# A change to a kernel

A Trainium2 kernel in raw Bass. Each change is traced through the code before it is run; then its result is given, and at the end why.

## The inputs

From the reference program:

~~~python
kernel_name = 'mk_prb_d1_jaxref_r4_f2e13b'
~~~

The reference program's inputs, by name, type and shape:

~~~text
L0_attn_x: float32 [16, 512, 256]
L0_attn_w_qkv: float32 [768, 256]
L0_attn_w_out: float32 [256, 256]
L0_ffn_wqkv: float32 [2, 256, 1536]
L0_ffn_q_scale: float32 [2, 64]
L0_ffn_k_scale: float32 [2, 64]
L0_ffn_wo: float32 [2, 512, 256]
L0_ffn_ln_g: float32 [2, 256]
L0_ffn_ln_b: float32 [2, 256]
L0_ffn_w1: float32 [2, 256, 1364]
L0_ffn_b1: float32 [2, 1364]
L0_ffn_w2: float32 [2, 682, 256]
L0_ffn_b2: float32 [2, 256]
~~~

## The kernel

This version passes the check below. Parts that the changes do not touch are left out, as marked.

~~~python
from contextlib import ExitStack
import numpy as np
import concourse.bass as bass
from concourse import mybir
ALU = mybir.AluOpType
ACT = mybir.ActivationFunctionType
AX = mybir.AxisListType
F32, F16, BF16, I32 = mybir.dt.float32, mybir.dt.float16, mybir.dt.bfloat16, mybir.dt.int32
P = 128
WSCALE = 1024.0
KBOOST = 32.0
EPS = 1e-5
# ... lines 13 to 15 left out
class Signal:
    def __init__(self, sem, name, per):
        self.sem, self.name, self.per, self.seen = sem, name, per, {}
    def up(self, I, n=1):
        self.seen[I.id] = self.seen.get(I.id, 0) + n
        return self.sem, n
    def at(self, I, n):
        return self.sem, I.b * self.per + (n + 1)
    def now(self, I):
        return self.at(I, self.seen[I.id])
    def before(self, I, k):
        return self.sem, (I.b - (k - 1)) * self.per + 1
class Inst:
    def __init__(self, id, par, add, first=False):
        self.id, self.par, self.add, self.first, self.b = id, par, add, first, None
# ... lines 31 to 36 left out
        self.tile, fills, frees = {}, dict.fromkeys(slots, 0), dict.fromkeys(slots, 0)
# ... lines 38 to 109 left out
class Walk:
    def __init__(self, phase, eng, name, batches_per_outer=0):
        self.ph, self.eng, self.name, self.bpo = phase, eng, name, batches_per_outer
    def run(self, steps, layer=None):
        for sec in self.ph.sections:
            if sec.loop:
                with self.eng.Fori(sec.loop[0], sec.loop[1]) as i:
                    self.body(sec, steps, i, layer)
            else:
                self.body(sec, steps, None, layer)
# ... lines 120 to 138 left out
    def is_full(self, *key):
        s, fills, _, _ = self.ph.plan.tile[(self.sec.name, self.I.id) + key]
        return At((self.ph.full[s], self._count(s, fills, 0) + 2), fills)
    def is_free(self, *key):
        s, _, frees, _ = self.ph.plan.tile[(self.sec.name, self.I.id) + key]
        return At((self.ph.free[s], self._count(s, frees, 1) + 1), frees)
    def is_drained(self, *key):
        s, _, frees, n_free = self.ph.plan.tile[(self.sec.name, self.I.id) + key]
        return At((self.ph.free[s], self._count(s, frees + n_free, 1) + 1), frees + n_free)
# ... lines 148 to 153 left out
    def fills(self, *key):
        return self.ph.full[self.slot(*key)], 1
    def frees(self, *key):
        return self.ph.free[self.slot(*key)], 1
    def slot(self, *key):
        return self.ph.plan.tile[(self.sec.name, self.I.id) + key][0]
# ... lines 160 to 173 left out
def xpos_tables(T, Dh, window, q_scale):
# ... lines 175 to 181 left out
    scale = base[None, :] ** power[:, None]
    scale = np.concatenate([scale, scale], -1)
# ... lines 184 to 197 left out
def full_attention_phase(nc, counts, x, w_qkv, w_out, out, attn_res):
    B, T, D = x.shape
    NT, NC = T // P, D // P
    H = 16
    DH = D // H
# ... lines 203 to 207 left out
    HB = DH // 2
    KR = 3 * DH
    S = P // 2
# ... lines 211 to 239 left out
    def a(name, par, add, first=False):
        return Inst(name, par, add, first)
    sections = [
# ... lines 243 to 245 left out
        Section("pairs", joined(woven(order, B=a("B_even", 0, lambda i: i * 2), T=a("T_odd", 1, lambda i: i * 2 - 1),
                                      A=a("A_odd", 1, lambda i: i * 2 + 1)),
                                woven(order, B=a("B_odd", 1, lambda i: i * 2 + 1), T=a("T_even", 0, lambda i: i * 2),
                                      A=a("A_even", 0, lambda i: i * 2 + 2))), loop=(1, B // 2 - 1)),
        Section("end", joined(woven(order, B=a("B_14", 0, lambda i: last - 1), T=a("T_13", 1, lambda i: last - 2),
                                    A=a("A_15", 1, lambda i: last)),
# ... lines 252 to 269 left out
    with ExitStack() as ctx:
        def sb(name, shape, dt):
            return ctx.enter_context(nc.sbuf_tensor("m_" + name, shape, dt))
        ph = Phase(nc, ctx, "m", counts, pools, sections, tiles_of)
        psum = {s: ctx.enter_context(nc.psum_tensor("m_" + s, [P, 1024], F32)) for s in pools["pair"]}
# ... lines 275 to 286 left out
        hi, lo = [[sb(f"{n}{r}", [P, 2, T], F16) for r in range(2)] for n in ("hi", "lo")]
        QT, KT = [[sb(f"{n}{p}", [P, NP2, T], F16) for p in range(2)] for n in ("QT", "KT")]
# ... lines 289 to 291 left out
        OT = [sb(f"OT{r}", [P, T], F32) for r in range(2)]
# ... lines 293 to 318 left out
        def _(pe):
# ... lines 320 to 324 left out
            def xt(I):
# ... lines 326 to 341 left out
            def pv(I):
# ... lines 343 to 408 left out
        def _(act):
# ... lines 410 to 417 left out
            def xt(I):
# ... lines 419 to 421 left out
            def pv(I):
# ... lines 423 to 459 left out
        def _(dve):
# ... lines 461 to 465 left out
            dve.scalar_tensor_tensor(wq_l[:, :, D:3 * D], stage_q[:, :, D:3 * D], WSCALE, wq_h[:, :, D:3 * D],
                                     ALU.mult, ALU.subtract).then_inc(w_lo, 1)
            dve.wait_ge(w_hi, 3)
            dve.scalar_tensor_tensor(wo_l[:], stage_o, WSCALE, wo_h[:], ALU.mult, ALU.subtract).then_inc(w_lo, 1)
            dve.wait_ge(w_lo, 3)
            for m in KT:
                for e in range(2):
                    dve.memset(m[e * S + S // 2:(e + 1) * S, :, :], 1.0).then_inc(const_done, 1)
# ... lines 474 to 490 left out
            def ln_apply(I, link):
                dve.wait_ge(*rstd_ready.at(I, 1))
                if not I.first:
                    dve.wait_ge(*xn_stored.before(I, 1))
                for t in range(NT):
                    dve.tensor_scalar(xn[:, t, :], xin[:, t, :], mv[:, t, 0:1], rstd[:, t:t + 1],
                                      ALU.subtract, ALU.mult).then_inc(*xn_ready.up(I))
            def xt(I):
                dve.wait_ge(*xT_h_ready.at(I, 1))
                dve.tensor_tensor(xT_l[:].rearrange("p c t -> p (c t)"), psum[w.slot("XT")][:, :],
                                  xT_h[:].rearrange("p c t -> p (c t)"), ALU.subtract)\
                    .then_inc(*w.frees("XT"))
            def pq(I, i):
                dve.wait_ge(*w.is_full("PQ", i))
                if not I.first:
                    dve.wait_ge(*lo_ready.before(I, 1))
                ps = psum[w.slot("PQ", i)][:, :].rearrange("p (s t) -> p s t", s=2)
                dve.tensor_tensor(rc[i][:], ps, cos_t[:].unsqueeze(1).to_broadcast([P, 2, T]), ALU.mult)
                dve.tensor_tensor(rs[i][:], ps[:, ::-1, :], sin_t[:], ALU.mult).then_inc(*w.frees("PQ", i))
            def m1(I, h, u):
                dve.wait_ge(*w.is_full("M1", h, u))
                pr, t = h // 2, 2 * (h % 2) + u
                dve.tensor_reduce(negm[:, t, pr // 2, :, pr % 2], psum[w.slot("M1", h, u)][:, :].rearrange("p (a k) -> p a k", a=2),
                                  AX.X, ALU.max, negate=True).then_inc(*w.frees("M1", h, u))
            def mo(I, g):
                dve.wait_ge(*w.is_full("MO", g))
                ps = psum[w.slot("MO", g)][:, 0:T].rearrange("p (a v) -> p a v", v=VW)
                ready = rden_late if g >= NG_EARLY else rden_early
                dve.reciprocal(rden[:], ps[:, :, DH]).then_inc(*ready.up(I))
                dve.wait_ge(*ready.now(I))
                dve.tensor_tensor(on[:, :, g * HG * DH:(g + 1) * HG * DH].rearrange("p t (j d) -> p t j d", j=HG),
                                  ps[:, :, 0:DH].rearrange("p (t j) d -> p t j d", j=HG),
                                  rden[:].rearrange("p (t j) -> p t j", j=HG).unsqueeze(3).to_broadcast([P, NT, HG, DH]),
                                  ALU.mult).then_inc(*w.frees("MO", g))
            def mt(I):
                dve.wait_ge(*oT_h_ready.at(I, 1))
                dve.tensor_tensor(oT_l[:].rearrange("p c t -> p (c t)"), psum[w.slot("MT")][:, :],
                                  oT_h[:].rearrange("p c t -> p (c t)"), ALU.subtract)\
                    .then_inc(*w.frees("MT"))
            def mp(I):
                dve.wait_ge(*w.is_full("MP"))
                dve.wait_ge(*res_stored.at(I, 0))
                dve.wait_ge(*xr_loaded.at(I, 16))
                dve.scalar_tensor_tensor(res[:].rearrange("p t d -> p (t d)"), psum[w.slot("MP")][:, :], 1 / WSCALE,
                                         xr[:].rearrange("p t d -> p (t d)"), ALU.mult, ALU.add)\
                    .then_inc(*w.frees("MP"))
# ... lines 537 to 539 left out
        def _(pool):
# ... lines 541 to 547 left out
            def ln(I, part):
# ... lines 549 to 554 left out
                if not I.first:
                    pool.wait_ge(*xn_ready.before(I, 1))
# ... lines 557 to 562 left out
                pool.tensor_tensor(rstd[:], rstd[:], tmp[:], ALU.mult).then_inc(*rstd_ready.up(I))
            def pq(I, i):
                pool.wait_ge(*w.is_drained("PQ", i))
                pool.tensor_tensor(rc[i][:], rc[i][:], rs[i][:], ALU.add).then_inc(*summed.up(I))
            def sp_(I, i):
                pool.wait_ge(*hi_ready.at(I, i + 1))
                pool.tensor_tensor(lo[i][:], rc[i][:], hi[i][:], ALU.subtract).then_inc(*lo_ready.up(I))
            w.run({"LN": ln, "PQ": pq, "SP": sp_})
        @block.sync
        def _(sp):
# ... lines 573 to 581 left out
            def stack(I, k):
                i, pair = divmod(k, 4)
                dst, order_ = ((QT, (hi, lo, hi)), (KT, (hi, hi, lo)))[i]
# ... lines 585 to 588 left out
                for part, src in enumerate(order_):
                    r0 = e * S + part * DH + half * HB
                    sp.dma_start(dst[I.par][r0:r0 + HB, :, :], src[i][e * S:(e + 1) * S, half, :]).then_inc(*stacked.up(I, 16))
# ... lines 592 to 601 left out
            def mmax(I, g):
                hold(w.is_drained("MM", g))
# ... lines 604 to 606 left out
            def mp(I):
                hold(w.is_drained("MP"))
# ... lines 609 to 615 left out
def layers_phase(nc, counts, wqkv, q_scale, k_scale, wo, ln_g, ln_b, w1, b1, w2, b2, out, attn_res):
    B, T, D = out.shape
    L = wqkv.shape[0]
    NT, NC = T // P, D // P
    W = P
    INNER = wo.shape[1]
    H = 8
    DH = INNER // H
    NP_ = H // 2
    HID = w2.shape[1]
    NF = -(-HID // P)
    TAIL = HID - (NF - 1) * P
    NK = 2 * (NT - 1) * W + W
    G32 = 32
    HALF = P // 2
    base_cos, base_sin = xpos_tables(T, DH, W, 8.0)
# ... lines 632 to 634 left out
    last_only[L - 1] = 1.0
    last_only_d = nc.inline_tensor(last_only, name="last_only").ap()
    order = {
        "PE": """C.V,0 C.V,1 C.V,2 C.V,3 A.XT C.ST,0 A.QK,0 C.ST,1 A.QK,1 C.ST,2 A.QK,2 C.ST,3 A.QK,3 F.W1,0 F.W1,1 C.L1,0 C.L1,1
# ... lines 639 to 648 stand in the diff
        "SP": """F.W2,0 A.XT N.LX F.W2,1 F.W2,2 C.XR N.XH""",
    }
    a = lambda n, add: Inst(n, 0, add)
    prep = a("prep", lambda i: 0)
    sections = [
        Section("weights", {engine: [("WB", prep)] for engine in ENGINES}),
        Section("first", woven(order, A=a("A_first", lambda i: 0))),
        Section("second", woven(order, A=a("A_second", lambda i: 1), C=a("C_second", lambda i: 0))),
        Section("third", woven(order, A=a("A_third", lambda i: 2), C=a("C_third", lambda i: 1), N=a("N_third", lambda i: 0))),
        Section("rounds", woven(order, A=a("A", lambda i: i), C=a("C", lambda i: i - 1), N=a("N", lambda i: i - 2),
                                F=a("F", lambda i: i - 3)), loop=(3, B)),
# ... lines 660 to 664 left out
    def tiles_of(step):
        kind, I, *r = step
        return {
# ... lines 668 to 679 left out
            "W1": lambda: [(("W1", *r), "pair", 1)],
            "W2": lambda: [(("W2",), "pair", 1 if r[0] == 0 else None)],
        }.get(kind, lambda: [])()
    with ExitStack() as ctx:
        def sb(name, shape, dt):
            return ctx.enter_context(nc.sbuf_tensor("f_" + name, shape, dt))
        ph = Phase(nc, ctx, "f", counts, pools, sections, tiles_of, outer=L, slow={"QK": 2.5})
        psum = {s: ctx.enter_context(nc.psum_tensor("f_" + s, [P, 1024], F32)) for s in pools["pair"]}
# ... lines 688 to 693 stand in the diff
        b1_t, bias, b2_t = sb("b1", [P, 2, NF], F32), sb("bias", [P, 2, NF], F32), sb("b2", [P, D], F32)
        is_last = sb("is_last", [P, 1], F32)
        ident, identb, identf = sb("ident", [P, P], F16), sb("identb", [P, P], BF16), sb("identf", [P, P], F32)
        masks, mask0, sel = sb("masks", [P, 2, P], BF16), sb("mask0", [P, 2, P], BF16), sb("sel", [P, H, P], BF16)
# ... lines 698 to 713 stand in the diff
        stats, mv = sb("stats", [P, NT, 2, 6], F32), sb("mv", [P, NT, 2], F32)
        var, rstd, tmp = sb("var", [P, NT], F32), sb("rstd", [P, NT], F32), sb("tmp", [P, NT], F32)
        xh = sb("xh", [P, NT, D], F32)
        xhT_h, xhT_l = sb("xhT_h", [P, NC, T], F16), sb("xhT_l", [P, NC, T], F16)
        G, hp_ = [[sb(f"{n}{r}", [P, T], F32) for r in range(k)] for n, k in (("G", 2), ("hp", 3))]
# ... lines 719 to 728 stand in the diff
        wq_loaded, w1_loaded, wo_loaded, tables_loaded = S("wq_loaded"), S("w1_loaded"), S("wo_loaded"), S("tables_loaded")
        w_hi, w_lo, w1_scaled, tables_done = S("w_hi"), S("w_lo"), S("w1_scaled"), S("tables_done")
        x_loaded, xT_h_ready, sq_ready, rn_link = S("x_loaded"), S("xT_h_ready"), S("sq_ready"), S("rn_link")
# ... lines 732 to 742 stand in the diff
        N_CONST, N_MASK = 7, 12
        out_v = out.rearrange("b (t p) d -> b p t d", p=P)
        res_v = attn_res.rearrange("b (t p) d -> b p t d", p=P)
        block = ctx.enter_context(nc.Block())
# ... lines 747 to 756 left out
        def hidden(g, f):
            return slice(g * HID + f * P, g * HID + f * P + rows(f))
        @block.tensor
        def _(pe):
# ... lines 761 to 763 left out
            def weight_bias(I):
                K = layer_inst(w.layer)
                pe.wait_ge(*w1_loaded.at(K, w1_loaded.per))
                pe.wait_ge(*w.is_free("WB"))
# ... lines 768 to 772 left out
                mm.then_inc(*w.fills("WB"))
                pe.wait_ge(*w_lo.at(K, 4))
                pe.wait_ge(*tables_done.at(K, 4))
            def to_columns(key, src, ready):
# ... lines 777 to 782 left out
                mm.then_inc(*w.fills(key))
            def xt(I):
                to_columns("XT", xs, x_loaded.at(I, 16))
            def qk(I, t):
                pe.wait_ge(*xT_ready.at(I, 1))
                pe.wait_ge(*w.is_free("QK", t))
                project("QK", t, (0, INNER))
            def project(key, t, cols):
# ... lines 791 to 796 left out
                mm.then_inc(*w.fills(key, t))
            def v_(I, t):
                pe.wait_ge(*xT_ready.at(I, 1))
                pe.wait_ge(*w.is_free("V", t))
                project("V", t, (2 * INNER,))
            def st(I, t):
                for key, ready, parts in (("STa", q_lo_ready, (qst, khh)), ("STb", stack_ready, (klt,))):
# ... lines 804 to 806 left out
                    for i, m in enumerate(parts):
                        for h in range(H if key == "STa" else NP_):
                            src = m[t][:, h, :] if key == "STa" else m[t][:, h * P:(h + 1) * P]
                            mm = pe.transpose(ps[:, (i * H + h) * P:(i * H + h + 1) * P], src, ident[:])
                    mm.then_inc(*w.fills(key, t))
            def l1(I, hp):
                w.wait(w.is_drained("STa", NT - 1), w.is_free("L1", 2 * hp))
                pe.wait_ge(*w.is_free("L1", 2 * hp + 1))
                tiles = [psum[w.slot("L1", 2 * hp + e)] for e in range(2)]
                for n in range(NT):
# ... lines 817 to 823 stand in the diff
                        half = slice(e * HALF, (e + 1) * HALF)
                        mm = pe.matmul(ps[:, (2 * n + lo) * W:2 * (n + 1) * W], QT[half, 2 * hp + e, n * W:(n + 1) * W],
                                       KH[half, 2 * hp + e, (n - 1 + lo) * W:(n + 1) * W], start=False, stop=True, skip_group_check=True)
                        if n == NT - 1:
                            mm.then_inc(*w.fills("L1", 2 * hp + e))
            def lm(I):
                pe.wait_ge(*negm_ready.at(I, 1))
                pe.wait_ge(*w.is_free("LM"))
# ... lines 832 to 834 left out
                mm.then_inc(*w.fills("LM"))
            def l2(I, hp):
                w.wait(w.is_drained("LM"), w.is_free("L2", 2 * hp))
                pe.wait_ge(*w.is_free("L2", 2 * hp + 1))
                def dst(e, j):
# ... lines 840 to 847 left out
                for e in range(2):
                    h = 2 * hp + e
                    for j in range(NT):
                        pe.matmul(dst(e, j), KH[:, h, j * W:(j + 1) * W], QT[:, h, q(j)], start=False, stop=False, skip_group_check=True)
                for j in range(NT):
                    for e in range(2):
                        half = slice(e * HALF, (e + 1) * HALF)
                        mm = pe.matmul(dst(e, j), KL[half, hp, j * W:(j + 1) * W], QT[half, 2 * hp + e, q(j)], start=False, stop=True,
                                       skip_group_check=True)
# ... lines 857 to 872 stand in the diff
                for c in (2 * half, 2 * half + 1):
                    for t in range(NT):
                        mm = pe.transpose(psum[w.slot("OT", half)][:, (c % 2) * T + t * P:(c % 2) * T + (t + 1) * P],
                                          on[:, t, c * P:(c + 1) * P], identf[:])
                mm.then_inc(*w.fills("OT", half))
            def to_rows(key, tiles, cs, n_k, parts, w_h, w_l):
                for t in tiles:
                    for c in cs:
                        for k, (a_, b_) in enumerate(((parts[0], w_h), (parts[0], w_l), (parts[1], w_h))):
                            mm = pe.matmul(psum[w.slot(key)][:, t * D:(t + 1) * D], a_[:, c, t * P:(t + 1) * P], b_[:, c, :],
                                           start=(c == 0 and k == 0 and t % 2 == 0), stop=(c == n_k - 1 and k == 2),
                                           skip_group_check=True)
                return mm
            def wo_(I, c):
                pe.wait_ge(*w.is_drained("OT", c // 2))
                if c == 0:
                    pe.wait_ge(*w.is_free("WO"))
                mm = to_rows("WO", range(NT), (c,), NP_, (oT_h, oT_l), wo_h, wo_l)
                if c == NP_ - 1:
                    mm.then_inc(*w.fills("WO"))
            def xh_(I):
                to_columns("XH", xh, xh_ready.at(I, 1))
# ... lines 895 to 900 stand in the diff
                            mm = pe.matmul(psum[w.slot("W1", f)][0:rows(f), g * T:(g + 1) * T], a_[:, c, hidden(g, f)], b_[:, c, :],
                                           start=(c == 0 and k == 0), stop=(c == NC - 1 and k == 2))
                mm.then_inc(*w.fills("W1", f))
            def w2_(I, part):
                if part == 0:
                    pe.wait_ge(*w.is_free("W2"))
                pe.wait_ge(*hl_ready.at(I, NF * (part + 1) // 3))
                mm = to_rows("W2", range(NT), range(NF * part // 3, NF * (part + 1) // 3), NF, (hT_h, hT_l), w2_h, w2_l)
                if part == 2:
                    mm.then_inc(*w.fills("W2"))
# ... lines 911 to 914 left out
        def _(act):
            w = Walk(ph, act, "ACT", B)
            act.wait_ge(const_done, N_CONST)
            def weight_hi(I):
                K = layer_inst(w.layer)
                act.wait_ge(*wq_loaded.at(K, wq_loaded.per))
                act.activation(wq_h[:], st_q, ACT.Copy, scale=WSCALE).then_inc(*w_hi.up(K))
                act.wait_ge(*wo_loaded.at(K, wo_loaded.per))
                act.activation(wo_h[:], st_o, ACT.Copy, scale=WSCALE).then_inc(*w_hi.up(K))
# ... lines 924 to 934 stand in the diff
            def qk(I, t):
                act.wait_ge(*w.is_full("QK", t))
                if t > 0:
                    act.wait_ge(*ss_ready.at(I, t))
                act.activation(sq[:], psum[w.slot("QK", t)][:, :], ACT.Square).then_inc(*sq_ready.up(I))
# ... lines 940 to 949 stand in the diff
                act.activation(q_hi(t), src[:, 0].rearrange("p (c e) d -> p c e d", e=2), ACT.Copy)
                act.activation(khh[t][:, :, :].rearrange("p h (s d) -> p h s d", s=2),
                               src[:, 1].unsqueeze(2).to_broadcast([P, H, 2, DH]), ACT.Copy).then_inc(*hi_ready.up(I))
            def st(I, t):
                act.wait_ge(*w.is_full("STa", t))
                act.activation(qkt[:, 0:2 * H, t * P:(t + 1) * P],
                               psum[w.slot("STa", t)][:, :].bitcast(F16).rearrange("p (h t) -> p h t", h=2 * H),
                               ACT.Copy).then_inc(*w.frees("STa", t))
                act.wait_ge(*w.is_full("STb", t))
                act.activation(KL[:, :, t * P:(t + 1) * P],
                               psum[w.slot("STb", t)][:, :].bitcast(F16)[:, 0:NP_ * P].rearrange("p (h t) -> p h t", h=NP_),
                               ACT.Copy).then_inc(*w.frees("STb", t))
            def lm(I):
# ... lines 963 to 974 stand in the diff
                    .then_inc(*oT_h_ready.up(I))
            def xh_(I):
                act.wait_ge(*w.is_full("XH"))
                act.activation(xhT_h[:].rearrange("p c t -> p (c t)"), psum[w.slot("XH")][:, :], ACT.Copy).then_inc(*xhT_h_ready.up(I))
# ... lines 979 to 985 stand in the diff
                act.wait_ge(*w.is_drained("W1", f))
                act.activation(hT_h[0:n, f, :], hp_[f % 3][0:n, :], ACT.Copy, scale=1 / WSCALE).then_inc(*hh_ready.up(I))
# ... lines 988 to 994 stand in the diff
            w = Walk(ph, dve, "DVE", B)
            dve.memset(mT[:], 0.0).then_inc(const_done, 1)
            dve.memset(negm4[:].rearrange("p t g h -> p (t g h)"), 0.0).then_inc(const_done, 1)
            dve.memset(vl[:, :, :, DH:DH + 1].rearrange("p t h o -> p (t h) o"), 1.0).then_inc(const_done, 1)
            dve.memset(x1s[:].rearrange("p t d -> p (t d)"), 0.0).then_inc(const_done, 1)
            for m in (xT_h, xT_l):
# ... lines 1001 to 1007 stand in the diff
            def weights(I):
                K = layer_inst(w.layer)
                dve.wait_ge(*w_hi.at(K, 1))
                dve.scalar_tensor_tensor(wq_l[:], st_q, WSCALE, wq_h[:], ALU.mult, ALU.subtract).then_inc(*w_lo.up(K))
                dve.wait_ge(*w_hi.at(K, 2))
                dve.scalar_tensor_tensor(wo_l[:], st_o, WSCALE, wo_h[:], ALU.mult, ALU.subtract).then_inc(*w_lo.up(K))
                dve.wait_ge(*w_hi.at(K, 3))
                dve.scalar_tensor_tensor(w2_l[:, 0:NF - 1, :], st_2[:, 0:NF - 1, :], WSCALE, w2_h[:, 0:NF - 1, :],
                                         ALU.mult, ALU.subtract)
                dve.scalar_tensor_tensor(w2_l[0:TAIL, NF - 1, :], st_2[0:TAIL, NF - 1, :], WSCALE, w2_h[0:TAIL, NF - 1, :],
                                         ALU.mult, ALU.subtract).then_inc(*w_lo.up(K))
                dve.wait_ge(*tables_loaded.at(K, tables_loaded.per))
                for i in range(2):
                    dve.tensor_tensor(cos_t[:, :, i, :], cos_t[:, :, i, :],
                                      qk_scale[:, i:i + 1, :].to_broadcast([P, NT, DH]), ALU.mult).then_inc(*tables_done.up(K))
                    dve.tensor_tensor(sin_t[:, :, i, :].rearrange("p t (s d) -> p t s d", s=2),
                                      sin_t[:, :, i, :].rearrange("p t (s d) -> p t s d", s=2),
                                      qk_scale[:, i, :].rearrange("p (s d) -> p s d", s=2)[:, ::-1, :].unsqueeze(1)
                                      .to_broadcast([P, NT, 2, DH // 2]), ALU.mult).then_inc(*tables_done.up(K))
                dve.wait_ge(*w1_loaded.at(K, w1_loaded.per))
                dve.wait_ge(*w.is_full("WB"))
                wb = psum[w.slot("WB")][:, 0:2 * NF].rearrange("p (g f) -> p g f", g=2)
                dve.tensor_tensor(bias[:, :, 0:NF - 1], wb[:, :, 0:NF - 1], b1_t[:, :, 0:NF - 1], ALU.add)
                dve.tensor_tensor(bias[0:TAIL, :, NF - 1], wb[0:TAIL, :, NF - 1], b1_t[0:TAIL, :, NF - 1], ALU.add)\
                    .then_inc(*w.frees("WB"))
                for c in range(NC):
                    dve.tensor_scalar(st_1[:, c, :], st_1[:, c, :], lng[:, c:c + 1], WSCALE, ALU.mult, ALU.mult)\
                        .then_inc(*w1_scaled.up(K))
                dve.wait_ge(*w1_scaled.at(K, NC))
# ... lines 1037 to 1042 stand in the diff
                dve.wait_ge(*xT_h_ready.at(I, 1))
                dve.tensor_tensor(xT_l[:, :, 1:T + 1], psum[w.slot("XT")][:, :].rearrange("p (c t) -> p c t", c=NC),
                                  xT_h[:, :, 1:T + 1], ALU.subtract).then_inc(*w.frees("XT"))
                dve.memset(mark_x[:], 0.0).then_inc(*xT_ready.up(I))
            def qk(I, t):
                ps = psum[w.slot("QK", t)]
                dve.wait_ge(*sq_ready.at(I, t + 1))
                dve.tensor_reduce(ss[:, t, :], sq[:].rearrange("p (h d) -> p h d", d=DH), AX.X, ALU.add).then_inc(*ss_ready.up(I))
                if t == 0:
                    dve.wait_ge(*q_lo_ready.before(I, 1))
# ... lines 1053 to 1067 stand in the diff
                    dve.wait_ge(*rn_link.now(I))
                def flat(m):
                    return m[:].rearrange("p t h -> p (t h)")
                dve.wait_ge(*ss_ready.at(I, NT))
                dve.wait_ge(*u_ready.before(I, 1))
                link(dve.tensor_scalar(flat(ss), flat(ss), (NORM_MIN * WSCALE) ** 2, None, ALU.max))
                rsqrt(dve, link, flat(ss), flat(rn), flat(rt))
                dve.memset(mark_v[:], 0.0).then_inc(*rn_ready.up(I))
            def sh(I, t):
                dve.wait_ge(*hi_ready.at(I, t + 1))
                dve.tensor_tensor(klt[t][:].rearrange("p (h d) -> p h d", h=H), u[t][:, INNER:].rearrange("p (h d) -> p h d", h=H),
                                  khh[t][:, :, 0:DH], ALU.subtract).then_inc(*stack_ready.up(I))
            def l1(I, hp):
                for h in (2 * hp, 2 * hp + 1):
                    dve.wait_ge(*w.is_full("L1", h))
                    dve.tensor_reduce(negm[:, :, h], psum[w.slot("L1", h)][:, :].rearrange("p (n k) -> p n k", n=NT),
                                      AX.X, ALU.max, negate=True).then_inc(*w.frees("L1", h))
            def lm(I):
                dve.wait_ge(*w.is_drained("L1", H - 1))
                dve.tensor_copy(negm4[:, :, :, 0:H], negm[:].unsqueeze(2).to_broadcast([P, NT, P // G32, H])).then_inc(*negm_ready.up(I))
            def pv(I, hp):
                dve.wait_ge(*w.is_full("PV", hp))
                ps = psum[w.slot("PV", hp)][:, :].rearrange("p (e r) -> p e r", e=2)[:, :, 0:NT * (DH + 1)]\
                    .rearrange("p e (t d) -> p e t d", t=NT)
                dve.reciprocal(rden[:, hp], ps[:, :, :, DH]).then_inc(*rden_ready.up(I))
                dve.wait_ge(*rden_ready.now(I))
                dve.tensor_tensor(on[:, :, hp * P:(hp + 1) * P].rearrange("p t (e d) -> p e t d", e=2), ps[:, :, :, 0:DH],
                                  rden[:, hp].unsqueeze(3).to_broadcast([P, 2, NT, DH]), ALU.mult).then_inc(*w.frees("PV", hp))
            def ot(I, half):
                dve.wait_ge(*oT_h_ready.at(I, half + 1))
                dve.tensor_tensor(oT_l[:, 2 * half:2 * half + 2, :].rearrange("p c t -> p (c t)"), psum[w.slot("OT", half)][:, :],
                                  oT_h[:, 2 * half:2 * half + 2, :].rearrange("p c t -> p (c t)"), ALU.subtract)\
                    .then_inc(*w.frees("OT", half))
            def wo_(I, c):
                if c < NP_ - 1:
                    return
                dve.wait_ge(*w.is_full("WO"))
                dve.wait_ge(*xr_loaded.at(I, 16))
                dve.wait_ge(*shifted.before(I, 1))
                dve.wait_ge(*xb_ready.before(I, 1))
                dve.scalar_tensor_tensor(x1[:].rearrange("p t d -> p (t d)"), psum[w.slot("WO")][:, :], 1 / WSCALE,
                                         xr[:].rearrange("p t d -> p (t d)"), ALU.mult, ALU.add).then_inc(*w.frees("WO"))
                dve.memset(mark_v[:], 0.0).then_inc(*x1_ready.up(I))
            def zb(I):
                dve.wait_ge(*xb_ready.at(I, 1))
                dve.wait_ge(*ar_loaded.at(I, 16))
                dve.scalar_tensor_tensor(xb[:].rearrange("p t d -> p (t d)"), ar[:].rearrange("p t d -> p (t d)"), is_last[:, 0:1],
                                         xb[:].rearrange("p t d -> p (t d)"), ALU.mult, ALU.add).then_inc(*z_ready.up(I))
            def ln(I):
# ... lines 1117 to 1119 left out
                dve.wait_ge(*z_ready.before(I, 1))
# ... lines 1121 to 1136 left out
            def xh_(I):
                dve.wait_ge(*xhT_h_ready.at(I, 1))
                dve.tensor_tensor(xhT_l[:].rearrange("p c t -> p (c t)"), psum[w.slot("XH")][:, :],
                                  xhT_h[:].rearrange("p c t -> p (c t)"), ALU.subtract).then_inc(*w.frees("XH"))
                dve.memset(mark_h[:], 0.0).then_inc(*xhT_ready.up(I))
            def w1_(I, f):
                n = rows(f)
# ... lines 1144 to 1150 stand in the diff
                    return
                dve.wait_ge(*w.is_full("W2"))
                dve.wait_ge(*z_ready.at(I, 1))
# ... lines 1154 to 1160 stand in the diff
            w = Walk(ph, pool, "POOL", B)
            mats = (ident, identb, identf, sel, masks, mask0)
            for m in mats:
                pool.memset(m[:], 0.0).then_inc(mask_zero, 1)
# ... lines 1165 to 1168 left out
            for n, g in enumerate(range(0, P, G32)):
                pool.wait_ge(mask_done, 3 + n)
                pool.affine_select(out=sel[:], in_=sel[:], compare_op=ALU.not_equal, fill=1.0, base=-g,
                                   pattern=[[-1, H], [0, P]], channel_multiplier=1).then_inc(mask_done, 1)
            pool.affine_select(out=masks[:, 0, :], in_=masks[:, 0, :], compare_op=ALU.is_ge, fill=MASKED, base=0,
                               pattern=[[1, P]], channel_multiplier=-1).then_inc(mask_done, 1)
            pool.memset(mask0[:, 0, :], MASKED).then_inc(mask_done, 1)
            for m in (masks, mask0):
                pool.affine_select(out=m[:, 1, :], in_=m[:, 1, :], compare_op=ALU.is_ge, fill=MASKED, base=0,
                                   pattern=[[-1, P]], channel_multiplier=1).then_inc(mask_done, 1)
# ... lines 1179 to 1185 stand in the diff
                pool.tensor_tensor(u[t][:].rearrange("p (h d) -> p h d", d=DH), u[t][:].rearrange("p (h d) -> p h d", d=DH),
                                   rn[:, t, :].unsqueeze(2).to_broadcast([P, 2 * H, DH]), ALU.mult).then_inc(*u_ready.up(I))
            def sq_(I, t):
                pool.wait_ge(*hi_ready.at(I, t + 1))
                pool.tensor_tensor(q_lo(t), u[t][:, 0:INNER].rearrange("p (c e d) -> p c e d", c=NP_, e=2),
                                   q_hi(t), ALU.subtract).then_inc(*q_lo_ready.up(I))
            def h1(I, f):
                n = rows(f)
                pool.wait_ge(*hs_ready.at(I, f + 1))
                pool.tensor_tensor(hT_l[0:n, f, :], hp_[f % 3][0:n, :], hT_h[0:n, f, :], ALU.subtract).then_inc(*hl_ready.up(I))
            def l2(I, hp):
# ... lines 1197 to 1204 stand in the diff
                                       pattern=[[0, NT - 1], [-1, W]], channel_multiplier=1).then_inc(*masked.up(I))
            def ls(I):
                pool.wait_ge(*x1_ready.at(I, 1))
                pool.wait_ge(*y_stored.at(I, 0))
                pool.tensor_tensor(xb[:], x1[:], b2_t[:].unsqueeze(1).to_broadcast([P, NT, D]), ALU.add).then_inc(*xb_ready.up(I))
            with pool.Fori(0, L) as layer:
                w.run({"QK": qk, "NM": nm, "SQ": sq_, "H1": h1, "L2": l2, "LS": ls}, layer)
        @block.sync
        def _(sp):
# ... lines 1214 to 1216 left out
            def weights(I):
# ... lines 1218 to 1223 left out
                def load(done, dst, src):
                    sp.dma_start(dst, src, allow_slow_non_contiguous=True).then_inc(*done.up(K, 16))
# ... lines 1226 to 1243 left out
            def xt(I):
# ... lines 1245 to 1257 left out
            def w2_(I, part):
                if part < 2:
                    return
                hold(w.is_drained("W2"))
# ... lines 1262 to 1276 left out
    at = np.arange(n).reshape(3, -1)
# ... lines 1278 to 1294 left out
~~~

## The check

Each version is built for the chip and then run in the instruction-level simulator with its race detector on. The run must end, and the outputs must be finite and agree with the reference within bounds. A version can fail by a data race, a semaphore race, a deadlock, NaN or inf, wrong values, a read of memory that it has not written, or a refusal by the build. The simulator fills memory that was never written with NaN and refuses most reads of bytes that still belong to an earlier tile. The race detector takes semaphore waits and drains, with what follows from them, as order. Queue order serves between TensorE's matmuls and transposes, except in the row-tile case below; on another engine it does not order a compute instruction's write after an earlier compute instruction's read, whatever the distance. It also counts as data races, when nothing orders them, two engines on one PSUM bank and 32-partition quadrant, reads included; two matmuls from different row tiles of one tiling mode into one bank and quadrant; and two Pool instructions in which different Q7 cores both read or both write the same 16 partitions, the cores being counted from each operand's start partition. A wait on an engine's compute instruction covers its earlier compute instructions. Most reads of SBUF or PSUM bytes last written under another tensor's name are refused, padding included.

## Change 1, to the kernel above

~~~diff
--- before.py
+++ after.py
@@ -639,10 +639,10 @@
                F.W1,2 C.L1,2 C.L1,3 F.W1,3 F.W1,4 F.W1,5 C.LM F.W2,0 C.L2,0 F.W2,1 F.W2,2 C.L2,1 C.PV,0 C.L2,2 C.L2,3 C.PV,1 C.PV,2
                C.OT,0 C.PV,3 N.XH C.OT,1 C.WO,0 C.WO,1 C.WO,2 C.WO,3""",
         "ACT": """C.V,0 C.V,1 C.V,2 C.V,3 A.XT C.ST,0 A.QK,0 C.ST,1 A.QK,1 C.ST,2 A.QK,2 C.ST,3 A.QK,3 F.W1,0 F.W1,1 F.H1,0 F.W1,2
-               F.H1,1 F.W1,3 F.H1,2 F.W1,4 F.H1,3 F.W1,5 C.LM F.H1,4 F.H1,5 A.HI,0 C.L2,0 C.L2,1 C.L2,2 C.L2,3 C.OT,0 A.HI,1 N.XH
+               F.H1,1 F.W1,3 F.H1,2 F.W1,4 F.H1,3 F.W1,5 C.LM F.H1,4 F.H1,5 A.HI,0 C.L2,0 C.PH,0 C.L2,1 C.PH,1 C.L2,2 C.PH,2 C.L2,3 C.PH,3 C.OT,0 A.HI,1 N.XH
                C.OT,1 A.HI,2 A.HI,3""",
-        "DVE": """A.XT A.QK,0 A.QK,1 A.QK,2 A.QK,3 F.W1,0 F.W1,1 C.L1,0 C.L1,1 F.W1,2 C.L1,2 C.L1,3 C.LM A.RN F.W1,3 F.W1,4 F.W1,5
-               F.W2,0 N.LN F.W2,1 F.W2,2 A.SH,0 C.PV,0 C.PV,1 C.PV,2 C.OT,0 C.PV,3 N.XH C.OT,1 C.WO,0 C.WO,1 C.WO,2 C.WO,3 A.SH,1
+        "DVE": """C.V,0 C.V,1 C.V,2 C.V,3 A.XT A.QK,0 A.QK,1 A.QK,2 A.QK,3 F.W1,0 F.W1,1 C.L1,0 C.L1,1 F.W1,2 C.L1,2 C.L1,3 C.LM A.RN F.W1,3 F.W1,4 F.W1,5
+               F.W2,0 C.PL,0 N.LN F.W2,1 F.W2,2 C.PL,1 A.SH,0 C.PV,0 C.PL,2 C.PL,3 C.PV,1 C.PV,2 C.OT,0 C.PV,3 N.XH C.OT,1 C.WO,0 C.WO,1 C.WO,2 C.WO,3 A.SH,1
                A.SH,2 N.ZB A.SH,3""",
         "POOL": """A.QK,0 A.QK,1 A.QK,2 A.QK,3 F.H1,0 F.H1,1 F.H1,2 A.NM,0 F.H1,3 F.H1,4 F.H1,5 A.SQ,0 C.L2,0 C.L2,1 A.NM,1 C.L2,2 C.L2,3
                N.LS A.SQ,1 A.NM,2 A.SQ,2 A.NM,3 A.SQ,3""",
@@ -688,6 +688,7 @@
         wq_h, wq_l = sb("wq_h", [P, NC, 3 * INNER], F16), sb("wq_l", [P, NC, 3 * INNER], F16)
         wo_h, wo_l = sb("wo_h", [P, NP_, D], F16), sb("wo_l", [P, NP_, D], F16)
         w1_h, w1_l = sb("w1_h", [P, NC, 2 * HID], F16), sb("w1_l", [P, NC, 2 * HID], F16)
+        wt_h, wt_l = [sb(n, [P, NC, HALF + TAIL], F16) for n in ("wt_h", "wt_l")]
         w2_h, w2_l = sb("w2_h", [P, NF, D], F16), sb("w2_l", [P, NF, D], F16)
         cos_t, sin_t = sb("cos", [P, NT, 2, DH], F32), sb("sin", [P, NT, 2, DH], F32)
         qk_scale, lng, lnb = sb("qk_scale", [P, 2, DH], F32), sb("lng", [P, NC], F32), sb("lnb", [P, NC], F32)
@@ -698,16 +699,17 @@
         xs = sb("xs", [P, NT, D], F32)
         xT_h, xT_l = sb("xT_h", [P, NC, T + 2], F16), sb("xT_l", [P, NC, T + 2], F16)
         u = [sb(f"u{t}", [P, 2 * INNER], F32) for t in range(NT)]
-        bt, sq = [sb(f"bt{r}", [P, 2 * INNER], F32) for r in range(2)], sb("sq", [P, 2 * INNER], F32)
+        bt, sq = sb("bt", [P, 2 * INNER], F32), sb("sq", [P, 2 * INNER], F32)
         ss, rn, rt = [sb(n, [P, NT, 2 * H], F32) for n in ("ss", "rn", "rt")]
         qst, khh = [[sb(f"{n}{t}", [P, H, 2 * DH], F16) for t in range(NT)] for n in ("qst", "khh")]
         klt = [sb(f"klt{t}", [P, INNER], F16) for t in range(NT)]
         qkt = sb("qkt", [P, 2 * H + NP_, T], F16)
         QT, KH, KL = qkt[:, 0:H], qkt[:, H:2 * H], qkt[:, 2 * H:]
-        vl = sb("vl", [P, NT, H, DH + 1], F32)
+        vl = sb("vl", [P, NT, H, 2 * DH + 1], F16)
         negm, negm4, mT = sb("negm", [P, NT, H], BF16), sb("negm4", [P, NT, P // G32, G32], BF16), sb("mT", [P, T], BF16)
-        Pall = sb("Pl", [P, 4, NK], F32)
-        Pl = [Pall[:, r, :] for r in range(4)]
+        Pl = [sb(f"Pl{r}", [P, NK], F32) for r in range(2)]
+        Pall = sb("Ph", [P, 4, 2, NK], F16)
+        Pp = [Pall[:, r] for r in range(4)]
         rden, on = sb("rden", [P, NP_, 2, NT], F32), sb("on", [P, NT, INNER], F32)
         oT_h, oT_l = sb("oT_h", [P, NP_, T], F16), sb("oT_l", [P, NP_, T], F16)
         x1, x1s, xb = sb("x1", [P, NT, D], F32), sb("x1s", [P, NT, D // 2], F32), sb("xb", [P, NT, D], F32)
@@ -719,10 +721,10 @@
         hT_h, hT_l = sb("hT_h", [P, NF, T], F16), sb("hT_l", [P, NF, T], F16)
         ar, xr = xh, sb("xr", [P, NT, D], F32)
         mark_v, mark_p = sb("mark_v", [1, 1], F32), sb("mark_p", [1, 1], F32)
-        mark_l, mark_a = sb("mark_l", [1, H], F32), sb("mark_a", [1, 1], F32)
+        mark_l = sb("mark_l", [1, H], F32)
         mark_x, mark_h = sb("mark_x", [1, 1], F32), sb("mark_h", [1, 1], F32)
         st_q = qkt[:].rearrange("p h t -> p (h t)").bitcast(F32)[:, 0:NC * 3 * INNER].rearrange("p (c n) -> p c n", c=NC)
-        st_1 = Pall[:].rearrange("p r k -> p (r k)")[:, 0:NC * 2 * HID].rearrange("p (c n) -> p c n", c=NC)
+        st_1 = Pall[:].rearrange("p r e k -> p (r e k)").bitcast(F32)[:, 0:NC * 2 * HID].rearrange("p (c n) -> p c n", c=NC)
         st_2 = hT_h[:].rearrange("p f t -> p (f t)").bitcast(F32).rearrange("p (f n) -> p f n", f=NF)
         st_o = u[0][:].rearrange("p (f n) -> p f n", f=NP_)
         S = ph.new_signal
@@ -732,11 +734,12 @@
         bt_used, u_ready, hi_ready, ss_ready, stack_ready = S("bt_used"), S("u_ready"), S("hi_ready"), S("ss_ready"), S("stack_ready")
         rden_ready, oT_h_ready = S("rden_ready"), S("oT_h_ready")
         negm_ready = S("negm_ready")
-        rn_ready, vl_ready = S("rn_ready"), S("vl_ready")
+        rn_ready = S("rn_ready")
         x1_ready, shifted, ar_loaded, xb_ready, z_ready = S("x1_ready"), S("shifted"), S("ar_loaded"), S("xb_ready"), S("z_ready")
         ln_link, xh_ready, xhT_h_ready = S("ln_link"), S("xh_ready"), S("xhT_h_ready")
         g_ready, hh_ready, hl_ready, y_stored = S("g_ready"), S("hh_ready"), S("hl_ready"), S("y_stored")
         q_lo_ready, hs_ready, masked = S("q_lo_ready"), S("hs_ready"), S("masked")
+        p_hi_ready, p_lo_ready, v_hi_ready = S("p_hi_ready"), S("p_lo_ready"), S("v_hi_ready")
         xT_ready, xhT_ready, xr_loaded = S("xT_ready"), S("xhT_ready"), S("xr_loaded")
         sp_held = ctx.enter_context(nc.semaphore("f_sp_held"))
         const_done, mask_zero, mask_done = [ctx.enter_context(nc.semaphore("f_" + n)) for n in ("const_done", "mask_zero", "mask_done")]
@@ -817,7 +820,7 @@
                     for ps in tiles:
                         pe.matmul(ps[:, 2 * n * W:2 * (n + 1) * W], identb[:],
                                   (mask0 if n == 0 else masks)[:].rearrange("p a k -> p (a k)"),
-                                  start=True, stop=False, skip_group_check=True)
+                                  start=(n % 2 == 0), stop=False, skip_group_check=True)
                 for n in range(NT):
                     lo = 1 if n == 0 else 0
                     for e, ps in enumerate(tiles):
@@ -857,16 +860,18 @@
                         if j == NT - 1:
                             mm.then_inc(*w.fills("L2", 2 * hp + e))
             def pv(I, hp):
-                pe.wait_ge(*masked.at(I, 2 * (2 * hp + 2)))
+                pe.wait_ge(*p_lo_ready.at(I, 2 * hp + 2))
                 pe.wait_ge(*w.is_free("PV", hp))
                 for e in range(2):
                     h = 2 * hp + e
                     for t in range(NT):
                         for j in range(max(t - 1, 0), t + 1):
                             at = 2 * j + t - j
-                            mm = pe.matmul(psum[w.slot("PV", hp)][:, e * T + t * (DH + 1):e * T + (t + 1) * (DH + 1)],
-                                           Pl[h % 4][:, at * W:(at + 1) * W], vl[:, j, h, :], start=(t == 0), stop=(j == t),
-                                           skip_group_check=True)
+                            dst = psum[w.slot("PV", hp)][:, e * T + t * (DH + 1):e * T + (t + 1) * (DH + 1)]
+                            p_hi, p_lo = [Pp[h % 4][:, part, at * W:(at + 1) * W] for part in range(2)]
+                            pe.matmul(dst, p_hi, vl[:, j, h, 0:DH + 1], start=(t == 0), stop=False, skip_group_check=True)
+                            pe.matmul(dst[:, 0:DH], p_hi, vl[:, j, h, DH + 1:], start=False, stop=False, skip_group_check=True)
+                            mm = pe.matmul(dst, p_lo, vl[:, j, h, 0:DH + 1], start=False, stop=(j == t), skip_group_check=True)
                 mm.then_inc(*w.fills("PV", hp))
             def ot(I, half):
                 w.wait(w.is_drained("PV", 2 * half + 1), w.is_free("OT", half))
@@ -895,6 +900,13 @@
             def w1_(I, f):
                 pe.wait_ge(*xhT_ready.at(I, 1))
                 pe.wait_ge(*w.is_free("W1", f))
+                if f == NF - 1:
+                    for c in range(NC):
+                        for k, (a_, b_) in enumerate(((wt_h, xhT_h), (wt_l, xhT_h), (wt_h, xhT_l))):
+                            mm = pe.matmul(psum[w.slot("W1", f)][0:HALF + TAIL, 0:T], a_[:, c, :], b_[:, c, :],
+                                           start=(c == 0 and k == 0), stop=(c == NC - 1 and k == 2))
+                    mm.then_inc(*w.fills("W1", f))
+                    return
                 for g in range(2):
                     for c in range(NC):
                         for k, (a_, b_) in enumerate(((w1_h, xhT_h), (w1_l, xhT_h), (w1_h, xhT_l))):
@@ -924,11 +936,13 @@
                 act.activation(w2_h[:, 0:NF - 1, :], st_2[:, 0:NF - 1, :], ACT.Copy, scale=WSCALE)
                 act.activation(w2_h[0:TAIL, NF - 1, :], st_2[0:TAIL, NF - 1, :], ACT.Copy, scale=WSCALE).then_inc(*w_hi.up(K))
                 act.wait_ge(*w1_scaled.at(K, NC))
+                for g, c0 in ((1, 0), (0, HALF)):
+                    act.activation(wt_h[:, :, c0:c0 + TAIL], st_1[:, :, hidden(g, NF - 1)], ACT.Copy)
                 act.activation(w1_h[:], st_1, ACT.Copy).then_inc(*w_hi.up(K))
                 act.wait_ge(*w_lo.at(K, 4))
                 act.wait_ge(*tables_done.at(K, 4))
             def xt(I):
-                act.wait_ge(*vl_ready.before(I, 1))
+                act.wait_ge(*v_hi_ready.before(I, 1))
                 act.wait_ge(*w.is_full("XT"))
                 act.activation(xT_h[:, :, 1:T + 1], psum[w.slot("XT")][:, :].rearrange("p (c t) -> p c t", c=NC), ACT.Copy)\
                     .then_inc(*xT_h_ready.up(I))
@@ -940,10 +954,7 @@
             def v_(I, t):
                 act.wait_ge(*w.is_full("V", t))
                 act.activation(vl[:, t, :, 0:DH], psum[w.slot("V", t)][:, 0:INNER].rearrange("p (h d) -> p h d", h=H), ACT.Copy,
-                               scale=1 / WSCALE).then_inc(*w.frees("V", t))
-                if t == NT - 1:
-                    act.wait_ge(*w.is_drained("V", t))
-                    act.activation(mark_a[:], mark_a[:], ACT.Copy).then_inc(*vl_ready.up(I))
+                               scale=1 / WSCALE).then_inc(*v_hi_ready.up(I))
             def hi(I, t):
                 act.wait_ge(*u_ready.at(I, t + 1))
                 src = u[t][:].rearrange("p (i h d) -> p i h d", i=2, h=H)
@@ -963,12 +974,18 @@
                 act.wait_ge(*w.is_full("LM"))
                 act.activation(mT[:], psum[w.slot("LM")][:, :].bitcast(BF16)[:, 0:T], ACT.Copy).then_inc(*w.frees("LM"))
             def l2(I, hp):
+                for h in (2 * hp, 2 * hp + 1):
+                    act.wait_ge(*w.is_full("L2", h))
+                    if h >= 2:
+                        act.wait_ge(*p_lo_ready.at(I, h - 1))
+                    act.activation(Pl[h % 2][:], psum[w.slot("L2", h)][:, 0:NK], ACT.Exp, scale=1 / KBOOST)\
+                        .then_inc(*w.frees("L2", h))
+            def p_hi(I, hp):
                 if hp >= 2:
                     act.wait_ge(*w.is_full("PV", hp - 2))
                 for h in (2 * hp, 2 * hp + 1):
-                    act.wait_ge(*w.is_full("L2", h))
-                    act.activation(Pl[h % 4][:], psum[w.slot("L2", h)][:, 0:NK], ACT.Exp, scale=1 / KBOOST)\
-                        .then_inc(*w.frees("L2", h))
+                    act.wait_ge(*masked.at(I, 2 * h + 2))
+                    act.activation(Pp[h % 4][:, 0, :], Pl[h % 2][:], ACT.Copy).then_inc(*p_hi_ready.up(I))
             def ot(I, half):
                 act.wait_ge(*w.is_full("OT", half))
                 act.activation(oT_h[:, 2 * half:2 * half + 2, :].rearrange("p c t -> p (c t)"), psum[w.slot("OT", half)][:, :], ACT.Copy)\
@@ -979,7 +996,8 @@
             def w1_(I, f):
                 n = rows(f)
                 act.wait_ge(*w.is_full("W1", f))
-                act.activation(G[f % 2][0:n, :], psum[w.slot("W1", f)][0:n, T:2 * T], ACT.Gelu, bias=bias[0:n, 1, f:f + 1],
+                gates = psum[w.slot("W1", f)][0:n, T:2 * T] if f < NF - 1 else psum[w.slot("W1", f)][0:n, 0:T]
+                act.activation(G[f % 2][0:n, :], gates, ACT.Gelu, bias=bias[0:n, 1, f:f + 1],
                                scale=1 / WSCALE).then_inc(*g_ready.up(I))
             def h1(I, f):
                 n = rows(f)
@@ -988,7 +1006,7 @@
                 act.wait_ge(*hh_ready.now(I))
                 act.activation(hp_[f % 3][0:n, :], hp_[f % 3][0:n, :], ACT.Copy, scale=1 / WSCALE).then_inc(*hs_ready.up(I))
             with act.Fori(0, L) as layer:
-                w.run({"WB": weight_hi, "XT": xt, "QK": qk, "V": v_, "HI": hi, "ST": st, "LM": lm, "L2": l2, "OT": ot,
+                w.run({"WB": weight_hi, "XT": xt, "QK": qk, "V": v_, "HI": hi, "ST": st, "LM": lm, "L2": l2, "PH": p_hi, "OT": ot,
                        "XH": xh_, "W1": w1_, "H1": h1}, layer)
         @block.vector
         def _(dve):
@@ -1001,7 +1019,8 @@
                 dve.memset(m[:, :, 0:2], 0.0)
             for m in (hT_h, hT_l, w2_h, w2_l):
                 dve.memset(m[:, NF - 1, :], 0.0)
-            dve.memset(mark_a[:], 0.0)
+            for m in (wt_h, wt_l):
+                dve.memset(m[:].rearrange("p c n -> p (c n)"), 0.0)
             dve.memset(mark_v[:], 0.0).then_inc(const_done, 1)
             dve.wait_ge(const_done, N_CONST - 2)
             dve.memset(mark_v[:], 0.0).then_inc(const_done, 2)
@@ -1037,6 +1056,8 @@
                 dve.tensor_scalar(bias[:, 0, 0:NF - 1], bias[:, 0, 0:NF - 1], WSCALE, None, ALU.mult)
                 dve.tensor_scalar(bias[0:TAIL, 0, NF - 1:NF], bias[0:TAIL, 0, NF - 1:NF], WSCALE, None, ALU.mult)
                 dve.wait_ge(*w_hi.at(K, 4))
+                for g, c0 in ((1, 0), (0, HALF)):
+                    dve.tensor_tensor(wt_l[:, :, c0:c0 + TAIL], st_1[:, :, hidden(g, NF - 1)], wt_h[:, :, c0:c0 + TAIL], ALU.subtract)
                 dve.tensor_tensor(w1_l[:], st_1, w1_h[:], ALU.subtract).then_inc(*w_lo.up(K))
                 dve.wait_ge(*w_lo.at(K, 4))
             def xt(I):
@@ -1053,15 +1074,23 @@
                 dve.tensor_tensor(u[t][:].rearrange("p (i h d) -> p i h d", i=2, h=H),
                                   ps[:, :].rearrange("p (i h d) -> p i h d", i=2, h=H),
                                   cos_t[:, t, :, :].unsqueeze(2).to_broadcast([P, 2, H, DH]), ALU.mult)
-                if t > 1:
-                    dve.wait_ge(*bt_used.at(I, t - 1))
+                if t > 0:
+                    dve.wait_ge(*bt_used.at(I, t))
                 for i in range(2):
                     ins = dve.tensor_tensor(
-                        bt[t % 2][:, i * INNER:(i + 1) * INNER].rearrange("p (h s d) -> p h s d", h=H, s=2),
+                        bt[:, i * INNER:(i + 1) * INNER].rearrange("p (h s d) -> p h s d", h=H, s=2),
                         ps[:, i * INNER:(i + 1) * INNER].rearrange("p (h s d) -> p h s d", h=H, s=2)[:, :, ::-1, :],
                         sin_t[:, t, i, :].rearrange("p (s d) -> p s d", s=2).unsqueeze(1).to_broadcast([P, H, 2, DH // 2]),
                         ALU.mult)
                 ins.then_inc(*w.frees("QK", t))
+            def v_(I, t):
+                dve.wait_ge(*v_hi_ready.at(I, t + 1))
+                dve.scalar_tensor_tensor(vl[:, t, :, DH + 1:], psum[w.slot("V", t)][:, 0:INNER].rearrange("p (h d) -> p h d", h=H),
+                                         1 / WSCALE, vl[:, t, :, 0:DH], ALU.mult, ALU.subtract).then_inc(*w.frees("V", t))
+            def p_lo(I, hp):
+                for h in (2 * hp, 2 * hp + 1):
+                    dve.wait_ge(*p_hi_ready.at(I, h + 1))
+                    dve.tensor_tensor(Pp[h % 4][:, 1, :], Pl[h % 2][:], Pp[h % 4][:, 0, :], ALU.subtract).then_inc(*p_lo_ready.up(I))
             def rn_(I):
                 def link(ins):
                     ins.then_inc(*rn_link.up(I))
@@ -1144,7 +1173,8 @@
                 if f >= 3:
                     dve.wait_ge(*hl_ready.at(I, f - 2))
                 dve.wait_ge(*g_ready.at(I, f + 1))
-                dve.scalar_tensor_tensor(hp_[f % 3][0:n, :], psum[w.slot("W1", f)][0:n, 0:T], bias[0:n, 0, f:f + 1],
+                r0 = 0 if f < NF - 1 else HALF
+                dve.scalar_tensor_tensor(hp_[f % 3][0:n, :], psum[w.slot("W1", f)][r0:r0 + n, 0:T], bias[0:n, 0, f:f + 1],
                                          G[f % 2][0:n, :], ALU.add, ALU.mult).then_inc(*w.frees("W1", f))
             def w2_(I, part):
                 if part < 2:
@@ -1154,7 +1184,7 @@
                 dve.scalar_tensor_tensor(xb[:].rearrange("p t d -> p (t d)"), psum[w.slot("W2")][:, :], 1 / WSCALE,
                                          xb[:].rearrange("p t d -> p (t d)"), ALU.mult, ALU.add).then_inc(*w.frees("W2"))
             with dve.Fori(0, L) as layer:
-                w.run({"WB": weights, "XT": xt, "QK": qk, "RN": rn_, "SH": sh, "L1": l1, "LM": lm, "PV": pv, "OT": ot, "WO": wo_,
+                w.run({"WB": weights, "XT": xt, "QK": qk, "V": v_, "PL": p_lo, "RN": rn_, "SH": sh, "L1": l1, "LM": lm, "PV": pv, "OT": ot, "WO": wo_,
                        "LN": ln, "ZB": zb, "XH": xh_, "W1": w1_, "W2": w2_}, layer)
         @block.gpsimd
         def _(pool):
@@ -1179,7 +1209,7 @@
             pool.memset(mark_p[:], 0.0).then_inc(mask_done, 1)
             def qk(I, t):
                 pool.wait_ge(*w.is_drained("QK", t))
-                pool.tensor_tensor(u[t][:], u[t][:], bt[t % 2][:], ALU.add).then_inc(*bt_used.up(I))
+                pool.tensor_tensor(u[t][:], u[t][:], bt[:], ALU.add).then_inc(*bt_used.up(I))
             def nm(I, t):
                 pool.wait_ge(*bt_used.at(I, t + 1))
                 pool.wait_ge(*rn_ready.at(I, 1))
@@ -1197,8 +1227,8 @@
                 for h in (2 * hp, 2 * hp + 1):
                     pool.wait_ge(*w.is_drained("L2", h))
                     pool.tensor_tensor(mark_l[:, h:h + 1], mark_p[:], mark_p[:], ALU.add)
-                    own = Pl[h % 4][:].rearrange("p (j k) -> p j k", k=W)[:, 0:2 * NT - 1:2, :]
-                    nxt = Pl[h % 4][:].rearrange("p (j k) -> p j k", k=W)[:, 1:2 * NT - 1:2, :]
+                    own = Pl[h % 2][:].rearrange("p (j k) -> p j k", k=W)[:, 0:2 * NT - 1:2, :]
+                    nxt = Pl[h % 2][:].rearrange("p (j k) -> p j k", k=W)[:, 1:2 * NT - 1:2, :]
                     pool.affine_select(out=own, in_=own, compare_op=ALU.is_ge, fill=0.0, base=0,
                                        pattern=[[0, NT], [1, W]], channel_multiplier=-1).then_inc(*masked.up(I))
                     pool.affine_select(out=nxt, in_=nxt, compare_op=ALU.is_ge, fill=0.0, base=0,
~~~

### Trace

1. The diff, in order.
 - Order strings: ACT gains C.PH,0..3; DVE gains C.V,0..3 and C.PL,0..3.
 - New `wt_h`/`wt_l`; `bt` goes from two buffers to one; `vl` becomes F16 with 2*DH+1 columns; `Pl` is two F32 tiles; `Pall` is now F16 hi/lo, and `st_1` views it.
 - Signals: `vl_ready` goes, and with it the tile `mark_a`; `p_hi_ready`, `p_lo_ready`, `v_hi_ready` come.
 - PE: L1 mask `start`, PV in three products, the W1 tail in one 106-row product.
 - ACT: `wt_h` copies, V, L2, PH, tail gates.
 - DVE: `wt_l`, bt waits, V low part, PL, tail rows at HALF.
 - Pool: `bt`, `Pl[h % 2]`.

2. Shapes. [P,1024] tiles carry NC*T, NT*D and 2*INNER columns. The sizes consistent with them are T=512, D=256, INNER=512, DH=64 and NK=896. NF=6, and HID is taken as 682, so TAIL=42.
 `Pall` before: 4*896*4 = 14336 B. After: 4*2*896*2 = 14336 B. `st_1` needs 4*682*4 = 10912 B, so it fits the view.

3. Does SBUF hold it? The change adds 848 (wt) + 7168 (Pl) - 4096 (bt) - 64 (vl) - 4 = 3852 B.
 - Weights and tables: 12288+4096+10912+848+6144+4096+528 = 38912.
 - Biases, identities, masks: 1124+1024+3072 = 5220, giving 44132.
 - xs, xT, u, bt, sq, ss/rn/rt: 4096+4112+16384+4096+4096+768 = 33552, giving 77684.
 - qst/khh, klt, qkt, vl: 16384+4096+20480+8256 = 49216, giving 126900.
 - negm group, Pl, Ph, rden, on, oT: 2112+7168+14336+128+8192+8192 = 40128, giving 167028.
 - x1 group, statistics, xh, xhT, G/hp, hT, xr, marks: 10240+272+4096+4096+10240+12288+4096+48 = 45376, giving 212404.
 The Trainium skill's SBUF page gives about 208 KiB usable, or 212992 B. Rounding each small tensor up to 32 B adds roughly 400 B, near 212800. It fits, narrowly; other constants of the builder are not printed.

4. L1 mask with `start=(n % 2 == 0)`. Each n takes 256 fp32 columns, so n=0,1 share the first bank and n=2,3 the second. n=0 clears the whole bank's bits. n=1 then finds them clear and overwrites, as the skill's PSUM page states. QK with `start=False` adds onto both masks. With n=0, columns 0:128 hold only MASKED, and the diagonal block keeps a valid key. The row maximum is now over allowed keys alone. Entries outside the mask may exceed it in L2, but their exp stays F32 in `Pl` and is zeroed by `affine_select` before the F16 copy. Fine.

5. PV. For each e the bank starts with t=0's `p_hi` product over 65 columns. The next product adds v_lo on columns 0:64, then `p_lo` adds on 65. For t=1, columns 65:130 have clear bits, so the first product overwrites and the rest add; t=3 ends at column 260. The ones column sits at DH, and v_lo starts at DH+1 = 65, byte 130, a legal F16 address. Hi times hi, hi times lo and lo times hi leave only lo times lo out.

6. Who writes `vl` before PV? ACT writes 0:64 on a full V; DVE writes 65: after `v_hi_ready.at(I, t + 1)`, both in the same round. PE waits for `p_lo_ready.at(I, 2 * hp + 2)`, a DVE increment later than DVE's V steps, themselves behind ACT's. Overwriting last batch's `vl` sits behind V's fill, which PE issues after that batch's PV. The V bank is read by ACT, then DVE, never both at once, and DVE alone frees it.

7. The removed `vl_ready` guarded xT. `v_hi_ready.before(I, 1)` now asks for 4 increments per earlier batch: b=0 gives 1, b=1 gives 5, b=15 gives 61. C.V,3 precedes A.XT on ACT, and each V copy had waited for PE's fill. Closed.

8. `Pl` with two buffers. exp h=2 waits for `p_lo_ready.at(I, 1)`, DVE's read of h=0; h=7 waits for 6, the read of h=5. That DVE step follows `p_hi_ready`, so ACT's and Pool's accesses are covered. For h=0,1 there is no explicit wait. ACT's full L2 is issued by PE after last batch's PV,3, which waited for all 8 low parts. Ordered.

9. `Pp` has four buffers. PH,2 waits for PV,0 full before overwriting h=0,1; PH,3 waits for PV,1. DVE's low write follows `p_hi_ready`. `masked.at(I, 2 * h + 2)` gives 2, 4, ..., 16, two selects per head.

10. Can the new order block?
 - ACT L2,0 drains both heads; Pool masks; PH,0; DVE PL,0; ACT L2,1 gets 1 and 2.
 - DVE reaches PL,1 after F.W2,2, whose PE step follows L2,0 only and needs Pool H1,5, ahead of Pool C.L2,0.
 - PE PV,0 needs PL,0. ACT L2,2 needs PL,1; PH,2 needs PV,0.
 - DVE PV,0 precedes PL,2. PL,3 needs PH,3, which needs PE PV,1, which needs PL,1 and a slot freed by earlier readers.
 - PV,2 needs 6 and PV,3 needs 8; DVE gives both before its own PV,1.
 No cycle appears; the slot plan itself is left out.

11. Single `bt`: DVE t=1..3 waits for `bt_used.at(I, t)`, Pool's add of t-1, and Pool's QK steps stand first. For t=0, `q_lo_ready.before(I, 1)` lies behind Pool's four QK adds.

12. The W1 tail. `wt_*` is zeroed before DVE's counted `mark_v` memset; `const_done` still reaches 5, then 7. ACT writes `wt_h` before the fourth `w_hi`, DVE writes `wt_l` before the fourth `w_lo`, and PE waits for that. Gates land on partitions 0:42, values on 64:106, zeros between. ACT reads the bank first; DVE waits for `g_ready`. DVE's PSUM input starts at 64, while its SBUF inputs `bias` and `G` both start at 0, so no SBUF pair differs in quadrant.

13. `st_1` reloading against the last PV depends on holds that are left out. In the other direction, ACT and DVE both wait for `w_lo.at(K, 4)` before any `Pp` write.

14. Weighing: no certain fault was found. The riskiest new access is exp into `Pl[h % 2]`, closed by `act.wait_ge(*p_lo_ready.at(I, h - 1))` and, for h=0,1, by PE's order. The remaining exposure is the thin SBUF margin of step 3. The forecast is a pass.

Verdict before the run: it passes the check (chance of passing: 79 in 100).

### Result

The version passed the check.

## Why change 1 passed

A near version produced NaN or inf:

~~~text
NonfiniteError: f_rden has 704 nonfinite elements, 1.07421875%
~~~

From that version to this one:

~~~diff
--- before.py
+++ after.py
@@ -821,5 +821,5 @@
                         pe.matmul(ps[:, 2 * n * W:2 * (n + 1) * W], identb[:],
                                   (mask0 if n == 0 else masks)[:].rearrange("p a k -> p (a k)"),
-                                  start=True, stop=False, skip_group_check=True)
+                                  start=(n % 2 == 0), stop=False, skip_group_check=True)
                 for n in range(NT):
                     lo = 1 if n == 0 else 0
~~~

The weakest place is the row maximum. The mask products for n=0 and n=1 share one 2 KiB bank, as do those for n=2 and n=3. The Trainium skill's PSUM page states that a start clears the written-bits of the whole bank but leaves the data. With `start=True` on every n, the start for n=1 clears n=0's bits. The later QK product with `start=False` then overwrites n=0's mask, and likewise n=2's. `negm` for those query blocks therefore takes in forbidden keys.

`affine_select` zeroes those keys only after the exp. If a forbidden score is far above the allowed ones, every allowed exp is tiny. The old kernel had the same starts, but its F32 `Pl` fed PV directly, and such values survived there. Now `Pp` holds F16 high and low parts, and both can round to zero. The ones column then sums to 0 and `dve.reciprocal(rden[:, hp], ...)` gives inf, which is the likely path to the message `f_rden has 704 nonfinite elements`; the intermediate values are not printed.

`start=(n % 2 == 0)` clears each bank once. The odd n overwrites on clear bits, both masks stay live for the QK adds, and the maximum covers allowed keys only, so the largest allowed exp stays well inside F16. The deciding rule comes from the skill page, and the two runs agree with it.

On a chip. No chip run of this version is shown, and a pass in the simulator leaves that open.

The trace in hindsight. Step 4 decided it: it placed n=0,1 and n=2,3 in shared banks, had the odd mask product overwrite on clear bits, and concluded "The row maximum is now over allowed keys alone". It did not say why the narrower F16 probabilities make that necessary; the near version's message shows it. Recounting step 3 gives 3852 B of growth and a sum of 212404 B, but the fit under about 208 KiB rests on an assumed rounding. The pass settles that doubt about space for this build. Steps 10 and 13 lean on the slot plan and the SP holds, which are left out; the pass settles them for the simulator only.

To carry over. When softmax probabilities move from F32 to F16, check that the subtracted maximum covers only allowed keys. For masks added in PSUM, check that no second start in the same bank clears the written-bits of a mask still waiting for its product.
